# A change to a kernel

A Trainium2 kernel in raw Bass. Each change is traced through the code before it is run; then its result is given, and at the end why.

## The inputs

The reference program's inputs, by name, type and shape:

~~~text
L0_attn_hidden_states: float32 [2, 1024, 256]
L0_attn_Wq: float32 [2048, 256]
L0_attn_Wk: float32 [2048, 256]
L0_attn_Wv: float32 [2048, 256]
L0_attn_conv_q: float32 [2048, 4]
L0_attn_conv_k: float32 [2048, 4]
L0_attn_conv_v: float32 [2048, 4]
L0_attn_A_log: float32 [16]
L0_attn_dt_bias: float32 [2048]
L0_attn_Wsv: float32 [128, 128]
L0_attn_Wb1: float32 [32, 3]
L0_attn_bb1: float32 [32]
L0_attn_Wb2: float32 [1, 32]
L0_attn_bb2: float32 [1]
L0_attn_Wa1: float32 [32, 3]
L0_attn_ba1: float32 [32]
L0_attn_Wa2: float32 [1, 32]
L0_attn_ba2: float32 [1]
L0_attn_Wg1: float32 [128, 256]
L0_attn_Wg2: float32 [2048, 128]
L0_attn_bg2: float32 [2048]
L0_attn_norm_w: float32 [128]
L0_attn_Wo: float32 [256, 2048]
L0_ffn_w1: float32 [704, 256]
L0_ffn_w2: float32 [704, 256]
L0_ffn_w3: float32 [256, 704]
L1_attn_Wq: float32 [2048, 256]
L1_attn_Wk: float32 [512, 256]
L1_attn_Wv: float32 [512, 256]
L1_attn_Wo: float32 [256, 2048]
L1_attn_bo: float32 [256]
L1_ffn_w_gate_up: float32 [2048, 256]
L1_ffn_w_down: float32 [256, 1024]
L2_attn_wq: float32 [256, 256]
L2_attn_bq: float32 [256]
L2_attn_wk: float32 [256, 32]
L2_attn_bk: float32 [32]
L2_attn_wv: float32 [256, 32]
L2_attn_bv: float32 [32]
L2_attn_wo: float32 [256, 256]
L2_attn_bo: float32 [256]
L2_ffn_gate_weight: float32 [16, 256]
L2_ffn_fc_up_blocks_scale: float32 [16, 16, 128]
L2_ffn_fc_up_global_scale: float32 [1]
L2_ffn_fc_down_blocks_scale: float32 [16, 8, 256]
L2_ffn_fc_down_global_scale: float32 [1]
L2_ffn_fc_up_qweights: int32 [16, 256, 128]
L2_ffn_fc_down_qweights: int32 [16, 128, 256]
L3_attn_qkv_w: float32 [6144, 256]
L3_attn_out_w: float32 [256, 2048]
L3_attn_gate_w: float32 [2048, 256]
L3_attn_norm_w: float32 [2048]
L3_ffn_router_w: float32 [8, 256]
L3_ffn_w_gate: float32 [8, 256, 176]
L3_ffn_w_up: float32 [8, 256, 176]
L3_ffn_w_down: float32 [8, 176, 256]
L3_ffn_sw_gate: float32 [256, 704]
L3_ffn_sw_up: float32 [256, 704]
L3_ffn_sw_down: float32 [704, 256]
L3_ffn_shared_gate_w: float32 [256]
~~~

## The kernel

This version passes the check below. Parts that the changes do not touch are left out, as marked.

~~~python
from contextlib import ExitStack
import math
import numpy as np
import concourse.bass as bass
from concourse import mybir
ALU = mybir.AluOpType
ACT = mybir.ActivationFunctionType
F32 = mybir.dt.float32
I32 = mybir.dt.int32
AX = mybir.AxisListType.X
ds = bass.ds
P = 128
B, S, D = 2, 1024, 256
# ... lines 14 to 16 left out
NG = B * S // GRP
class Resident:
    pass
class Chain:
    def __init__(self, eng, sem, base):
        self.eng, self.sem, self.base, self.n, self.at = eng, sem, base, 0, {}
# ... lines 23 to 31 left out
    def link(self, instruction):
        self.need(self.did(instruction))
# ... lines 34 to 38 left out
def stage_semaphores(nc, c, prefix):
    held = []
    def sem(name):
        held.append(nc.alloc_semaphore(prefix + name))
        return held[-1]
# ... lines 44 to 48 left out
def store_output(nc, T, out):
    with nc.semaphore("stored") as stored, nc.Block() as block:
# ... lines 51 to 63 left out
TINY = 1e-10
W_Q, W_K, W_V, W_CONV, W_DT, W_A, W_BG = 0, 256, 512, 768, 780, 781, 782
W_O, W_G2, W_END = 783, 1039, 1167
def unit(t, off):
    return t - off if 0 <= t - off < NU0 else None
def delta_attention(nc, T, ins):
    with ExitStack() as c:
        sb = lambda n, s: c.enter_context(nc.sbuf_tensor("d_" + n, s, F32))
        sem = stage_semaphores(nc, c, "d_")
# ... lines 73 to 84 left out
        qkv = sb("qkv", [P, 3, 3, GRP])
# ... lines 86 to 100 left out
        TB, TT, Tm = sb("TB", [P, 2, P]), sb("TT", [P, 2, GRP]), sb("Tm", [P, GRP // 2])
        Xs = sb("Xs", [P, GRP // 2])
        khat, R, Dl = sb("khat", [P, GRP]), sb("R", [P, GRP]), sb("Dl", [P, GRP])
        St = sb("St", [P, 2, P])
        osq, og = sb("osq", [P, GRP]), sb("og", [P, 2, GRP])
        LAG = 4
        ms, rr = sb("ms", [P, NC]), sb("rr", [P, NC])
        psum = lambda n, s: c.enter_context(nc.psum_tensor("d_" + n, s, F32))
        fr = psum("fr", [P, 4, GRP])
        lpd, xy, ca, co = psum("lpd", [P, GRP]), psum("xy", [P, GRP]), psum("ca", [P, GRP]), psum("co", [P, GRP])
        tot_at = [2 * GRP - (2 * GRP >> lv) for lv in range(LV + 1)]
        xn, sq = T.f0w.rearrange("p a b -> p (a b)")[:, 0:NT * D].rearrange("p (t d) -> p t d", d=D), vtok[:].rearrange("p a (b d) -> p a b d", d=D)
        sq = sq.rearrange("p (g a) b d -> p g (a b) d", g=2)
        mean, var, rstd = sb("mean", [P, NG, NC]), sb("var", [P, NG, NC]), sb("rstd", [P, NG, NC])
        x_loaded = [sem(f"x_loaded{g}") for g in range(NG)]
        centred, squared, var_ready, rstd_ready = sem("centred"), sem("squared"), sem("var_ready"), sem("rstd_ready")
        xn_ready, turned, copied, filled = sem("xn_ready"), sem("turned"), sem("copied"), sem("filled")
        ORDER = [0, 2, 1, 3]
        turn_into = lambda i: ((lpd, xy), (ca, co))[i % 2]
        group = lambda t, g: t[:, g * NC:(g + 1) * NC]
        const_loaded, consts_set, tail_set = sem("const_loaded"), sem("consts_set"), sem("tail_set")
        loaded = [sem("loaded0"), sem("loaded1")]
# ... lines 123 to 129 stand in the diff
        beta_exp, rb_ready, al_mm, z_ready, rb_mm, mz_ready = sem("beta_exp"), sem("rb_ready"), sem("al_mm"), sem("z_ready"), sem("rb_mm"), sem("mz_ready")
        ez_ready, sp_ready, w_exp, w_ready, kq1_ready, dg_mm = sem("ez_ready"), sem("sp_ready"), sem("w_exp"), sem("w_ready"), sem("kq1_ready"), sem("dg_mm")
        diag_ready, out_spread, tt5_ready, tt6_ready, kh_mm, s0_ready = sem("diag_ready"), sem("out_spread"), sem("tt5_ready"), sem("tt6_ready"), sem("kh_mm"), sem("s0_ready")
        tg_mm, osq_ready, og_ready, ss_mm, ms_ready, ms_last = sem("tg_mm"), sem("osq_ready"), sem("og_ready"), sem("ss_mm"), sem("ms_ready"), sem("ms_last")
        rr_ready, yo_mm = sem("rr_ready"), sem("yo_mm")
        conv_k = {i: sem(f"conv_k_{i}") for i in (2,)}
        conv_q = {i: sem(f"conv_q_{i}") for i in (2,)}
        conv_v = {i: sem(f"conv_v_{i}") for i in (2,)}
        ezs_ready = {i: sem(f"ezs_ready_{i}") for i in (0, 2)}
        p_mm = {i: sem(f"p_mm_{i}") for i in (0, 1, 2, 3, 4, 5, 6)}
        masked = {i: sem(f"masked_{i}") for i in (0, 1, 2, 3, 4, 6)}
        scaled_kF = {i: sem(f"scaled_kF_{i}") for i in (0, 2, 4, 5, 6)}
        scaled_kq = {i: sem(f"scaled_kq_{i}") for i in (1, 3)}
        x_mm = {i: sem(f"x_mm_{i}") for i in (1, 2, 3, 4, 5, 6)}
        xs_ready = {i: sem(f"xs_ready_{i}") for i in (1, 2, 3, 4, 5, 6)}
        y_mm = {i: sem(f"y_mm_{i}") for i in (1, 2, 3, 4, 5)}
        tm_ready = {i: sem(f"tm_ready_{i}") for i in (2, 3, 4)}
        yt_mm = {i: sem(f"yt_mm_{i}") for i in (5, 6)}
        w_mm = {i: sem(f"w_mm_{i}") for i in (0, 1, 2, 3)}
        r_ready = {i: sem(f"r_ready_{i}") for i in (0, 1, 2, 3)}
        dl_mm = {i: sem(f"dl_mm_{i}") for i in (0, 1, 2, 3)}
        dl_ready = {i: sem(f"dl_ready_{i}") for i in (0, 1, 2, 3)}
# ... lines 152 to 172 left out
        TURNS = NU0 + 7
        with nc.Block() as block:
            @block.sync
            def _(sp):
# ... lines 177 to 193 left out
                for i in range(F0):
                    sp.dma_start(T.f0w[:, i], ins["f0w"][i]).then_inc(next_loaded, 16)
            @block.tensor
            def _(pe):
# ... lines 198 to 239 left out
                for t in range(TURNS):
# ... lines 241 to 347 left out
                    if (u := unit(t, 4)) is not None:
                        pe.wait_ge(kq1_ready, u + 1)
                        products(u, 0).then_inc(p_mm[0], 1)
                        for j in range(NC):
                            for r in range(NB):
                                last = nc.tensor.matmul(fr[band(r), 2, j * BW:(j + 1) * BW], kF[:, u % 2, blk(j, r)], qkv[:, u % 3, 0, blk(j, r)],
# ... lines 354 to 389 left out
                    if (u := unit(t, 4)) is not None:
                        pe.wait_ge(masked[1], u + 1)
                        in_blocks(0, low_b(1), Tb(1), range(NB), 0, 0).then_inc(x_mm[1], 1)
                    if (u := unit(t, 5)) is not None:
                        pe.wait_ge(r_ready[1], u + 1)
                        nc.tensor.matmul(ca[:, 0:P], TT[:, u % 2, ch_(1)], R[:, ch_(1)], start=True, stop=True).then_inc(dl_mm[1], 1)
                    if (u := unit(t, 4)) is not None:
                        pe.wait_ge(xs_ready[1], u + 1)
                        in_blocks(P, Xb, Tb(0), range(NB), 0, 0).then_inc(y_mm[1], 1)
                    if (u := unit(t, 2)) is not None:
                        if u == 0:
                            turn_group(2)
                            turn_group(3)
                            pe.wait_ge(const_loaded, 112)
                            pe.wait_ge(copied, KD * NG)
                            for i, bank in enumerate((lpd, xy, ca, co)):
                                for kd in range(KD):
                                    nc.tensor.matmul(bank[:], wg1[:, kd], T.xnT[:, kd, i * GRP:(i + 1) * GRP], start=(kd == 0), stop=(kd == KD - 1))
                    if (u := unit(t, 4)) is not None:
                        pe.wait_ge(scaled_kq[1], u + 1)
                        products(u, 2).then_inc(p_mm[2], 1)
                    if (u := unit(t, 5)) is not None:
# ... lines 412 to 425 stand in the diff
                    if (u := unit(t, 4)) is not None:
                        pe.wait_ge(masked[2], u + 1)
                        in_blocks(0, low_b(2), Tb(1), range(NB), 0, 0).then_inc(x_mm[2], 1)
                        pe.wait_ge(scaled_kF[2], u + 1)
                        products(u, 3).then_inc(p_mm[3], 1)
                    if (u := unit(t, 5)) is not None:
                        nc.tensor.matmul(co[:, ch_(1)], Dl[:, ch_(1)], MA[:, 2 + u % 2, ch_(1)], start=False, stop=True)
                        pe.wait_ge(r_ready[2], u + 1)
                        nc.tensor.matmul(ca[:, 0:P], TT[:, u % 2, ch_(2)], R[:, ch_(2)], start=True, stop=True).then_inc(dl_mm[2], 1)
                        nc.tensor.matmul(co[:, ch_(2)], St[:, u % 2], kq[:, u % 2, 1, ch_(2)], start=True, stop=False)
                    if (u := unit(t, 3)) is not None:
                        pe.wait_ge(a1_ready, u + 1)
                        for j in range(NC):
                            last = nc.tensor.transpose(fr[:, 1, ch_(j)], a1[:, j:j + 1].to_broadcast([P, P]), T.ident[:])
                        last.then_inc(al_mm, 1)
                    if (u := unit(t, 5)) is not None:
                        pe.wait_ge(dl_ready[2], u + 1)
                        nc.tensor.matmul(ca[:, 0:P], khat[:, ch_(2)], Dl[:, ch_(2)], start=True, stop=True).then_inc(s_mm[2], 1)
                    if t == TURNS - 2:
                        pe.wait_ge(next_summed, 1)
                        nc.tensor.matmul(fr[:, 0, 0:3], T.ones[:], T.f0sums[:, F0], start=True, stop=True).then_inc(next_mm, 1)
            @block.scalar
            def _(act):
# ... lines 449 to 458 left out
                square_group(1)
                spread_group(0)
                for t in range(TURNS):
                    if (u := unit(t, 4)) is not None:
                        if u >= 2:
                            act.wait_ge(og_ready, u - 1)
                        act.wait_ge(tg_mm, u + 1)
                        nc.scalar.activation(tg[:, u % 2], fr[:, 1, :], ACT.Tanh, bias=bgh[:, head(u) % 2], scale=0.5)
                    if (u := unit(t, 2)) is not None:
                        if u >= 2:
                            act.wait_ge(early_added, n_second(u))
                        if first(u):
                            act.wait_ge(conv_q[2], u + 1)
                        nc.scalar.activation(qkv[:, u % 3], qkv[:, u % 3], ACT.Silu).then_inc(silu, 1)
                    if (u := unit(t, 4)) is not None:
                        act.wait_ge(x_mm[1], u + 1)
                        nc.scalar.activation(Xs[:, 0:P], xy[:, 0:P], ACT.Copy).then_inc(xs_ready[1], 1)
                    if (u := unit(t, 5)) is not None:
                        act.wait_ge(dl_mm[1], u + 1)
                        nc.scalar.activation(Dl[:, ch_(1)], ca[:, 0:P], ACT.Copy).then_inc(dl_ready[1], 1)
                    if (u := unit(t, 3)) is not None:
# ... lines 480 to 492 stand in the diff
                        nc.scalar.activation(Xs[:, 0:P], xy[:, 0:P], ACT.Copy).then_inc(xs_ready[2], 1)
                    if (u := unit(t, 5)) is not None:
                        act.wait_ge(dl_mm[2], u + 1)
                        nc.scalar.activation(Dl[:, ch_(2)], ca[:, 0:P], ACT.Copy).then_inc(dl_ready[2], 1)
                    if (u := unit(t, 2)) is not None:
                        ch.after("err_sq", u)
                        nc.scalar.activation(sqs[:, 5], sqs[:, 5], ACT.Abs)
                        act.wait_ge(cross_ready, u + 1)
                        nc.scalar.activation(sqs[:, 2], fr[:, 3, :], ACT.Square).then_inc(vh_sq, 1)
                        if u < 2:
                            act.wait_ge(vt_mm, u + 1)
                        nc.scalar.activation(vtok[:, u % 4], fr[:, 0, :], ACT.Copy)
                    if (u := unit(t, 0)) is not None:
                        if u % 4 == 0:
                            act.wait_ge(*w_loaded(u))
                            nc.scalar.activation(negA[:, head(u) % 2], w_of(u)[:, W_A:W_A + 1], ACT.Exp)
                    if (u := unit(t, 3)) is not None:
                        act.wait_ge(z_ready, u + 1)
                        ch.did(nc.scalar.activation(ez[:], z[:], ACT.Abs, bias=w_of(u)[:, W_DT:W_DT + 1]), "ez_abs", u)
                    if (u := unit(t, 1)) is not None:
                        if u % 4 == 0:
# ... lines 514 to 547 left out
                    if (u := unit(t, 1)) is not None:
                        if u == 2:
                            act.wait_ge(proj_k, u + 1)
                        nc.scalar.activation(qkv[:, u % 3, 1], fr[:, 0, :], ACT.Copy, scale=tap(u, 1, 3)).then_inc(evac_k, 1)
# ... lines 552 to 573 left out
                    if (u := unit(t, 1)) is not None:
                        if u == 2:
                            act.wait_ge(proj_v, u + 1)
                        nc.scalar.activation(qkv[:, u % 3, 2], fr[:, 1, :], ACT.Copy, scale=tap(u, 2, 3)).then_inc(evac_v, 1)
# ... lines 578 to 598 left out
                    if (u := unit(t, 1)) is not None:
                        if u < 3:
                            act.wait_ge(proj_q, u + 1)
                        nc.scalar.activation(qkv[:, u % 3, 0], fr[:, 0, :], ACT.Copy, scale=tap(u, 0, 3)).then_inc(evac_q, 1)
# ... lines 603 to 619 left out
            def _(pool):
# ... lines 621 to 629 left out
                ch.link(nc.gpsimd.memset(pick[:], 0.0))
# ... lines 631 to 652 left out
                for t in range(TURNS):
# ... lines 654 to 698 left out
                    if (u := unit(t, 2)) is not None:
                        pool.wait_ge(w_ready, u + 1)
                        nc.gpsimd.tensor_tensor(kq[:, u % 2, 0], qkv[:, u % 3, 1], tot[:, u % 2, 0:GRP], ALU.mult)
# ... lines 702 to 710 left out
                    if (u := unit(t, 5)) is not None:
# ... lines 712 to 716 left out
                        nc.gpsimd.tensor_tensor(rr[:], ms[:], T.mhalf[:, 0:1].to_broadcast([P, NC]), ALU.pow).then_inc(rr_ready, 1)
# ... lines 718 to 739 left out
            def _(dve):
# ... lines 741 to 743 left out
                def convolve(u, x, i):
                    into = qkv[:, u % 3, x, 3 - i:]
# ... lines 746 to 754 left out
                def centre_group(i):
                    g = ORDER[i]
                    dve.wait_ge(x_loaded[g], 16 if i else 32)
                    ch.link(nc.vector.tensor_reduce(mean[:, g], group(T.x, g), AX, ALU.add))
                    ch.link(nc.vector.tensor_scalar(mean[:, g], mean[:, g], 1.0 / D, None, ALU.mult))
# ... lines 760 to 770 left out
                for t in range(TURNS):
# ... lines 772 to 795 left out
                    if (u := unit(t, 4)) is not None:
                        dve.wait_ge(w_exp, u + 1)
                        nc.vector.tensor_scalar(tot[:, u % 2, 0:GRP], tot[:, u % 2, 0:GRP], TINY, -TINY, ALU.add, ALU.add).then_inc(w_ready, 1)
# ... lines 799 to 820 left out
                    if (u := unit(t, 2)) is not None:
# ... lines 822 to 826 left out
                        dve.wait_ge(evac_v, u + 1)
# ... lines 828 to 830 left out
                    if (u := unit(t, 3)) is not None:
                        dve.wait_ge(norms_ready, u + 1)
                        ch.did(nc.vector.reciprocal(iu[:, 0], iu[:, 0]), "norms_inv", u)
# ... lines 834 to 839 left out
                    if (u := unit(t, 4)) is not None:
                        dve.wait_ge(rb_mm, u + 1)
                        nc.vector.tensor_tensor(kF[:, u % 2], qkv[:, u % 3, 1], fr[:, 2, :], ALU.mult)
# ... lines 843 to 845 left out
                    if (u := unit(t, 4)) is not None:
                        if u >= NU0 - 1:
                            dve.wait_ge(w_ready, u + 1)
                        nc.vector.tensor_tensor(kq[:, u % 2, 1], qkv[:, u % 3, 0], tot[:, u % 2, 0:GRP], ALU.mult).then_inc(kq1_ready, 1)
# ... lines 850 to 890 left out
                            dve.wait_ge(s_mm[0], u + 1)
                            nc.vector.tensor_copy(St[:, u % 2], ca[:, 0:P]).then_inc(s0_ready, 1)
                        if not first(u):
                            dve.wait_ge(s_mm[0], u + 1)
                            nc.vector.scalar_tensor_tensor(St[:, u % 2], St[:, u % 2], tot[:, u % 2, tot_at[LV]:tot_at[LV] + 1], ca[:, 0:P], ALU.mult, ALU.add).then_inc(s_ready[0], 1)
                    if (u := unit(t, 2)) is not None:
                        if not first(u):
                            dve.wait_ge(conv_q[2], u + 1)
                            nc.vector.tensor_tensor(qkv[:, u % 3, :, 0:3], qkv[:, u % 3, :, 0:3], esum[:], ALU.add).then_inc(early_added, 1)
                    if (u := unit(t, 3)) is not None:
                        dve.wait_ge(hid_silu, u + 1)
                        ch.did(nc.vector.scalar_tensor_tensor(hid3[:], hid[:], 1.0, bc(mlp[:, 4], 1, NC), ALU.mult, ALU.mult), "hid_w", u)
                    if (u := unit(t, 4)) is not None:
                        ch.did(nc.vector.tensor_tensor(c3(TB[:, 0]), bc(eye[:], 1, NC), c3(MB[:, 0]), ALU.subtract), "tt0_ready", u)
                        ch.after("tt0_ready", u)
                        nc.vector.transpose(TB[:, 1], TB[:, 0])
                        dve.wait_ge(p_mm[1], u + 1)
                        mask(u, 1).then_inc(masked[1], 1)
                    if (u := unit(t, 3)) is not None:
                        nc.vector.reciprocal(ik[:], st[:, u % 2, 0])
                    if (u := unit(t, 5)) is not None:
                        dve.wait_ge(w_mm[1], u + 1)
# ... lines 913 to 918 stand in the diff
                        if u >= NU0 - 2:
                            dve.wait_ge(yo_mm, u + 1)
                        xt = T.x[:, tok(u) // P + 2, :]
                        nc.vector.scalar_tensor_tensor(xt, fr[:, 2 + 2 // 2, (2 % 2) * D:(2 % 2 + 1) * D], rr[:, 2:2 + 1], xt, ALU.mult, ALU.add)
                    if (u := unit(t, 3)) is not None:
                        if u == 0:
                            ch.after("hid_w", u)
                        ch.did(nc.vector.tensor_reduce(ba[:], hid3[:].rearrange("p c (m j) -> p c m j", m=2), AX, ALU.add), "ba_ready", u)
                    if (u := unit(t, 7)) is not None:
                        xt = T.x[:, tok(u) // P + 3, :]
                        nc.vector.scalar_tensor_tensor(xt, fr[:, 2 + 3 // 2, (3 % 2) * D:(3 % 2 + 1) * D], rr[:, 3:3 + 1], xt, ALU.mult, ALU.add)
# ... lines 930 to 939 stand in the diff
                    if (u := unit(t, 5)) is not None:
                        dve.wait_ge(s_mm[1], u + 1)
                        nc.vector.scalar_tensor_tensor(St[:, u % 2], St[:, u % 2], tot[:, u % 2, tot_at[LV] + 1:tot_at[LV] + 1 + 1], ca[:, 0:P], ALU.mult, ALU.add).then_inc(s_ready[1], 1)
                    if (u := unit(t, 4)) is not None:
                        ch.after("tb_ready[1]", u)
                        nc.vector.transpose(TB[:, 1], TB[:, 0])
                        if u == 0:
                            dve.wait_ge(p_mm[2], u + 1)
# ... lines 948 to 954 stand in the diff
                        dve.wait_ge(w_mm[2], u + 1)
# ... lines 956 to 963 stand in the diff
                    if (u := unit(t, 7)) is not None:
                        xt = T.x[:, tok(u) // P + 0, :]
                        nc.vector.scalar_tensor_tensor(xt, fr[:, 2 + 0 // 2, (0 % 2) * D:(0 % 2 + 1) * D], rr[:, 0:0 + 1], xt, ALU.mult, ALU.add)
                    if (u := unit(t, 3)) is not None:
                        ch.after("be_1", u)
                        nc.vector.reciprocal(be[:], be[:])
                    if (u := unit(t, 2)) is not None:
                        nc.vector.tensor_tensor(sqs[:, 6], fr[:, 3, :], qkv[:, u % 3, 2], ALU.mult).then_inc(cross_ready, 1)
                    if (u := unit(t, 4)) is not None:
                        dve.wait_ge(p_mm[3], u + 1)
                        mask(u, 3).then_inc(masked[3], 1)
                    if (u := unit(t, 3)) is not None:
                        dve.wait_ge(al_mm, u + 1)
                        nc.vector.tensor_tensor(z[:], qkv[:, u % 3, 1], fr[:, 1, :], ALU.mult).then_inc(z_ready, 1)
                    if (u := unit(t, 5)) is not None:
                        dve.wait_ge(s_mm[2], u + 1)
                        nc.vector.scalar_tensor_tensor(St[:, u % 2], St[:, u % 2], tot[:, u % 2, tot_at[LV] + 2:tot_at[LV] + 2 + 1], ca[:, 0:P], ALU.mult, ALU.add).then_inc(s_ready[2], 1)
                    if (u := unit(t, 4)) is not None:
                        dve.wait_ge(y_mm[2], u + 1)
                        ch.did(nc.vector.tensor_tensor(TB[:, 0], TB[:, 0], xy[:, P:2 * P], ALU.subtract), "tb_ready[2]", u)
                        ch.after("tb_ready[2]", u)
                        nc.vector.transpose(TB[:, 1], TB[:, 0]).then_inc(tm_ready[2], 1)
# ... lines 986 to 994 left out
                    if (u := unit(t, 7)) is not None:
                        xt = T.x[:, tok(u) // P + 1, :]
                        nc.vector.scalar_tensor_tensor(xt, fr[:, 2 + 1 // 2, (1 % 2) * D:(1 % 2 + 1) * D], rr[:, 1:1 + 1], xt, ALU.mult, ALU.add).then_inc(y_read[1], 1)
# ... lines 998 to 1009 left out
                    if (u := unit(t, 5)) is not None:
                        dve.wait_ge(w_mm[3], u + 1)
                        nc.vector.scalar_tensor_tensor(R[:, ch_(3)], vtok[:, u % 4, ch_(3)], pw[:, u % 3, 0, 3:3+1], ca[:, 0:P], ALU.mult, ALU.subtract).then_inc(r_ready[3], 1)
                    if (u := unit(t, 4)) is not None:
                        ch.after("tb_ready[3]", u)
                        nc.vector.transpose(TB[:, 1], TB[:, 0]).then_inc(tm_ready[3], 1)
                    if (u := unit(t, 3)) is not None:
                        if u == 0:
                            ch.after("poly", u)
                        dve.wait_ge(ezs_ready[0], u + 1)
                        ch.did(factor(0), "factor[0]", u)
                        ch.after("factor[0]", u)
                        ch.did(factor(1), "factor[1]", u)
                    if TURNS - 6 <= t < TURNS - 2:
                        dve.wait_ge(next_loaded, 16 * F0)
                        if t < TURNS - 3:
                            for i in range(2 * (t - TURNS + 6), 2 * (t - TURNS + 6) + 2):
                                if i == F0 - 1:
                                    ch.did(nc.vector.tensor_reduce(T.f0sums[:, i, 0:2], T.f0w[:, i, 0:D].rearrange("p (k h f) -> p h k f", k=KD, h=2), mybir.AxisListType.XY, ALU.add, apply_absolute_value=True))
                                    ch.did(nc.vector.tensor_reduce(T.f0sums[:, i, 2:3], T.f0w[:, i, D:2 * D], AX, ALU.add, apply_absolute_value=True))
                                    continue
                                ch.did(nc.vector.tensor_reduce(T.f0sums[:, i], T.f0w[:, i].rearrange("p (a f) -> p a f", a=3), AX, ALU.add, apply_absolute_value=True))
# ... lines 1032 to 1043 stand in the diff
    TOTAL = NG * NTL
    HALF = NTL - 1 if half else None
    up_of = lambda t: D if t == HALF else up_cols
    TURN = min(5, NTL - 1)
    with ExitStack() as c:
        sb = lambda n, s: c.enter_context(nc.sbuf_tensor(name + n, s, F32))
        psum = lambda n, s: c.enter_context(nc.psum_tensor(name + n, s, F32))
        sem = stage_semaphores(nc, c, name)
        EARLY = early.tiles if early is not None else 0
        later = sb("ws", [P, NTL - EARLY, up_cols + D]) if NTL > EARLY and not ternary else None
        ws_of = lambda t: T.f0w[:, t] if ternary else early.ws[:, t] if t < EARLY else later[:, t - EARLY]
        later_qs = c.enter_context(nc.sbuf_tensor(name + "qs", [P, NTL - EARLY, up_cols + D], I32)) if raw is not None else None
        qs_of = lambda t: None if raw is None else later_qs[:, t - EARLY]
        gs = early.gs if raw is not None else None
        act1, hid = sb("act1", [P, 2, GRP]), sb("hid", [P, 3, GRP])
        xn, sq = sb("xn", [P, NC, D]), sb("sq", [P, NC, D])
        mean, var, rstd = sb("mean", [P, NC]), sb("var", [P, NC]), sb("rstd", [P, NC])
        pg, py = psum("pg", [P, 2, parts, GRP]), psum("py", [P, 2, GRP])
        flip = psum("flip", [P, 2, GRP]) if out is None else None
        spread_rows, gates, gates_stored, shared_row = spread if spread is not None else (None,) * 4
        later_gates = sb("gate", [P, 4 - len(early.gates), GRP]) if spread is not None and len(early.gates) < 4 else None
        gate = early.gates + [later_gates[:, i] for i in range(4 - len(early.gates))] if spread is not None else None
        shared = sb("shared", [P, 2, GRP]) if shared_row is not None else None
        loaded = None if ternary else [early.loaded[t] if t < EARLY else sem(f"loaded{t}") for t in range(NTL)]
        prepared, expanded, stored, summed, sum_mm = (sem("prepared"), sem("expanded"), sem("stored"),
# ... lines 1069 to 1077 left out
        with nc.Block() as block:
            @block.sync
            def _(sp):
# ... lines 1081 to 1095 left out
                for t in range(0 if ternary else NTL):
# ... lines 1097 to 1113 left out
            def _(pe):
# ... lines 1115 to 1131 left out
                for n in range(TOTAL):
                    g, t = divmod(n, NTL)
                    if g == 0:
                        if prepare is not None and t < EARLY:
                            pe.wait_ge(early.prepared, t + 1)
                        elif prepare is not None:
                            pe.wait_ge(prepared, t + 1 - EARLY)
# ... lines 1139 to 1156 left out
            def _(act):
                func = {"sigmoid": ACT.Sigmoid, "silu": ACT.Silu, "relu2": ACT.Relu}[kind]
# ... lines 1159 to 1188 left out
            def _(dve):
                ch = Chain(dve, dve_steps, 0)
                def add(g):
                    dve.wait_ge(y_part, (g + 1) * NTL)
                    for h in range(2):
                        xt = T.x[:, g * NC + 2 * h:g * NC + 2 * h + 2, :]
                        last = nc.vector.tensor_tensor(xt, py[:, h].rearrange("p (j d) -> p j d", j=2), xt, ALU.add)
                    last.then_inc(added, 1)
                def centre(g):
                    xt = T.x[:, g * NC:(g + 1) * NC, :]
                    dve.wait_ge(added, g + 1)
                    ch.link(nc.vector.tensor_reduce(mean[:], xt, AX, ALU.add))
                    ch.link(nc.vector.tensor_scalar(mean[:], mean[:], 1.0 / D, None, ALU.mult))
                    if g:
                        dve.wait_ge(turned, KD * g)
                    nc.vector.tensor_tensor(xn[:], xt, bc(mean[:], 2, D), ALU.subtract).then_inc(centred, 1)
                def spread_of(g):
                    dve.wait_ge(squared, g + 1)
                    ch.link(nc.vector.tensor_reduce(var[:], sq[:], AX, ALU.add))
# ... lines 1208 to 1211 left out
                if prepare is not None:
                    for t in range(EARLY, 2):
                        if not ternary:
                            dve.wait_ge(loaded[t], 16 if raw is None else 32)
                        prepare(ch, t, ws_of(t), qs_of(t), gs).then_inc(prepared, 1)
                for n in range(TOTAL):
                    g, t = divmod(n, NTL)
                    if prepare is not None and g == 0 and t + 2 < NTL:
                        if not ternary:
                            dve.wait_ge(loaded[t + 2], 16 if raw is None else 32)
                        prepare(ch, t + 2, ws_of(t + 2), qs_of(t + 2), gs).then_inc(prepared, 1)
# ... lines 1223 to 1227 left out
                    if spread is not None:
# ... lines 1229 to 1235 left out
                        ch.link(nc.vector.tensor_tensor(h, a1, over[lo:], ALU.mult))
# ... lines 1237 to 1253 left out
QT = S // P
RISE = [7, 0, 6, 1, 5, 2, 4, 3]
def causal_attention(nc, T, ins):
    with ExitStack() as c:
        sb = lambda n, s: c.enter_context(nc.sbuf_tensor("c_" + n, s, F32))
        sem = stage_semaphores(nc, c, "c_")
# ... lines 1260 to 1271 left out
        sc, tp, po, py = psum("sc", [P, 2, 2, GRP]), psum("tp", [P, 2, GRP]), psum("po", [P, GRP]), psum("py", [P, GRP])
# ... lines 1273 to 1304 left out
        with nc.Block() as block:
            @block.sync
            def _(sp):
# ... lines 1308 to 1318 left out
                for t in range(T.f1.tiles):
# ... lines 1320 to 1474 left out
            def _(dve):
                ch = Chain(dve, dve_steps, 0)
                xt = T.x[:, (NG - 1) * NC:]
                ch.link(nc.vector.tensor_reduce(mean[:], xt, AX, ALU.add))
                ch.link(nc.vector.tensor_scalar(mean[:], mean[:], 1.0 / D, None, ALU.mult))
                nc.vector.tensor_tensor(xn[:], xt, bc(mean[:], 2, D), ALU.subtract).then_inc(centred, 1)
                dve.wait_ge(squared, 1)
                ch.link(nc.vector.tensor_reduce(var[:], sq[:], AX, ALU.add))
# ... lines 1483 to 1495 left out
                def add(n):
# ... lines 1497 to 1500 left out
                    xt = T.x[:, batch(n // QT) * QT + tile(n), :]
                    nc.vector.scalar_tensor_tensor(xt, py[:, 0:D], rinv[:, n % 4:n % 4 + 1], xt, ALU.mult, ALU.add).then_inc(added, 1)
# ... lines 1503 to 1505 left out
                for n in range(STEPS):
# ... lines 1507 to 1509 left out
                    nc.vector.reciprocal(rinv[:, n % 4:n % 4 + 1], rsum[:, n % 4:n % 4 + 1]).then_inc(rec, 1)
# ... lines 1511 to 1515 left out
def two_best(nc, ch, E, p, rest, key, sel, both, top, tot, order, weights, floor, parts=(0, 1, 2, 3)):
    TTS = lambda o, a, b, op: ch.link(nc.vector.tensor_tensor(o, a, b, op))
    def pick():
        ch.link(nc.vector.tensor_reduce(top[:], rest[:], AX, ALU.max))
        TTS(key[:], rest[:], bc(top[:], 2, E), ALU.is_equal)
        TTS(key[:], key[:], bc(order[:, 16 - E:16], 1, NT), ALU.mult)
        ch.link(nc.vector.tensor_reduce(top[:], key[:], AX, ALU.max))
        TTS(sel[:], key[:], bc(top[:], 2, E), ALU.is_equal)
    if 0 in parts:
        ch.link(nc.vector.tensor_reduce(tot[:], p[:], AX, ALU.add))
        ch.link(nc.vector.reciprocal(tot[:], tot[:]))
        TTS(p[:], p[:], bc(tot[:], 2, E), ALU.mult)
        ch.link(nc.vector.tensor_copy(rest[:], p[:]))
    if 1 in parts:
        pick()
        ch.link(nc.vector.tensor_copy(both[:], sel[:]))
        ch.link(nc.vector.tensor_scalar(sel[:], sel[:], 2.0, None, ALU.mult))
# ... lines 1533 to 1536 left out
    if 3 in parts:
        TTS(p[:], p[:], both[:], ALU.mult)
        ch.link(nc.vector.tensor_reduce(tot[:], p[:], AX, ALU.add))
        if floor:
            ch.link(nc.vector.tensor_scalar(tot[:], tot[:], floor, None, ALU.add))
        ch.link(nc.vector.reciprocal(tot[:], tot[:]))
# ... lines 1543 to 1546 left out
def rotary_attention(nc, T, ins):
    with ExitStack() as c:
        sb = lambda n, s: c.enter_context(nc.sbuf_tensor("r_" + n, s, F32))
        sem = stage_semaphores(nc, c, "r_")
# ... lines 1551 to 1565 left out
        lg, e1, p, key, sel, both = [sb(n, [P, NT, E2]) for n in ("lg", "e1", "p", "key", "sel", "both")]
# ... lines 1567 to 1609 left out
        for use in range(2 * NT):
# ... lines 1611 to 1632 left out
        with nc.Block() as block:
            @block.sync
            def _(sp):
                sp.dma_start(bo[:], ins["b2o"]).then_inc(late_loaded, 16)
                sp.dma_start(T.f2.gs[:], ins["gs"]).then_inc(T.f2.gs_loaded, 16)
                for t in range(T.f2.tiles):
# ... lines 1639 to 1820 left out
            def _(act):
# ... lines 1822 to 1876 left out
                ch.link(nc.scalar.activation(e1[:], lg[:], ACT.Abs))
                ch.link(nc.scalar.activation(e1[:], e1[:], ACT.Exp, scale=-1.0))
# ... lines 1879 to 1909 left out
            def _(dve):
# ... lines 1911 to 1925 left out
                def late_centre():
                    xt = T.x[:, (NG - 1) * NC:]
                    ch.link(nc.vector.tensor_reduce(mean[:], xt, AX, ALU.add))
                    ch.link(nc.vector.tensor_scalar(mean[:], mean[:], 1.0 / D, None, ALU.mult))
                    nc.vector.tensor_tensor(xn[:], xt, bc(mean[:], 2, D), ALU.subtract).then_inc(late_centred, 1)
                def late_variance():
                    dve.wait_ge(late_squared, 1)
                    ch.link(nc.vector.tensor_reduce(var[:], sq[:], AX, ALU.add))
# ... lines 1934 to 1959 left out
                def normalise(t):
# ... lines 1961 to 1963 left out
                    nc.vector.reciprocal(rinv[:, t % 2], otok[:, t % 2, :, D2]).then_inc(inverted, 1)
# ... lines 1965 to 1968 left out
                for s in range(ALL):
# ... lines 1970 to 1984 left out
                    if s == 8:
                        dve.wait_ge(softplus_ready, 1)
                        ch.link(nc.vector.tensor_scalar(lg[:], lg[:], 0.0, None, ALU.min))
                        ch.link(nc.vector.tensor_tensor(lg[:], lg[:], e1[:], ALU.subtract))
                        ch.link(nc.vector.tensor_reduce(top[:], lg[:], AX, ALU.max))
# ... lines 1990 to 1999 left out
                for t in range(T.f2.tiles):
                    dve.wait_ge(T.f2.loaded[t], 32)
                    dequantise(nc, ch, T.f2.ws[:, t], T.f2.qs[:, t], T.f2.gs).then_inc(T.f2.prepared, 1)
# ... lines 2003 to 2007 left out
def decay_attention(nc, T, ins):
    with ExitStack() as c:
        sb = lambda n, s: c.enter_context(nc.sbuf_tensor("e_" + n, s, F32))
        sem = stage_semaphores(nc, c, "e_")
# ... lines 2012 to 2027 left out
        lg, e1, p, key, sel, both = [sb(n, [P, NT, E3]) for n in ("lg", "e1", "p", "key", "sel", "both")]
# ... lines 2029 to 2034 left out
        py = c.enter_context(nc.psum_tensor("e_py", [P, 2, GRP], F32))
# ... lines 2036 to 2053 left out
        with nc.Block() as block:
# ... lines 2055 to 2246 left out
            def _(dve):
                ch = Chain(dve, dve_steps, 0)
                def late_centre():
                    xt = T.x[:, (NG - 1) * NC:]
                    ch.link(nc.vector.tensor_reduce(mean[:], xt, AX, ALU.add))
                    ch.link(nc.vector.tensor_scalar(mean[:], mean[:], 1.0 / D, None, ALU.mult))
                    nc.vector.tensor_tensor(xn[:], xt, bc(mean[:], 2, D), ALU.subtract).then_inc(late_centred, 1)
                def late_variance():
                    dve.wait_ge(late_squared, 1)
                    ch.link(nc.vector.tensor_reduce(var[:], sq[:], AX, ALU.add))
# ... lines 2257 to 2260 left out
                for n in range(N + 2):
# ... lines 2262 to 2277 left out
                    if n < N:
                        dve.wait_ge(loaded[n % 3], 16 * (n // 3) + 16)
                        dve.wait_ge(pj_read, 4 * n + 2)
                        nc.vector.tensor_scalar(qkT[:, n % 2], qkT[:, n % 2], TINY, -TINY, ALU.add, ALU.add).then_inc(rounded, 1)
# ... lines 2282 to 2284 left out
                        nc.vector.tensor_scalar(v[:, n % 2], v[:, n % 2], TINY, -TINY, ALU.add, ALU.add).then_inc(v_ready, 1)
# ... lines 2286 to 2299 left out
                        nc.vector.tensor_scalar(kvd[:, n % 2], kvd[:, n % 2], TINY, -TINY, ALU.add, ALU.add).then_inc(kvd_ready, 1)
# ... lines 2301 to 2324 left out
                    if u >= 0 and u % NU3 == NU3 - 1:
# ... lines 2326 to 2328 left out
                        for k in range(4):
                            xt = T.x[:, gu * 4 + k, :]
                            last = nc.vector.scalar_tensor_tensor(xt, py[:, k // 2, (k % 2) * D:(k % 2 + 1) * D], rms[:, k:k + 1], xt, ALU.mult, ALU.add)
# ... lines 2332 to 2338 left out
                    if n == ROUTE + 1:
                        ch.need(ch.n)
                        ch.link(nc.vector.tensor_reduce(top[:], lg[:], AX, ALU.max))
# ... lines 2342 to 2346 left out
                    if n == ROUTE + 7:
                        dve.wait_ge(shared_ready, 1)
                        ch.link(nc.vector.tensor_scalar(T.g3[:, E3], zs[:], 0.5, 0.5, ALU.mult, ALU.add))
                        dve.sem_inc(gates_ready, 1)
def build_program(nc, ins, out, stages):
    with ExitStack() as c:
        sb = lambda n, s: c.enter_context(nc.sbuf_tensor(n, s, F32))
        T = Resident()
        T.x, T.xnT = sb("x_res", [P, NT, D]), sb("xnT", [P, KD, B * S])
        T.ident, T.ones, T.mhalf = sb("ident", [P, P]), sb("ones", [P, P]), sb("mhalf", [P, 1])
        T.ins = ins
        T.ternary = sb("ternary", [P, 3])
        T.g2, T.g3 = sb("g2", [P, E2, NT]), sb("g3", [P, E3 + 1, NT])
        T.w2 = T.g2[:].rearrange("p e t -> p t e")
        T.w3 = T.g3[:, 0:E3].rearrange("p e t -> p t e")
        T.out = out
        T.gates3 = nc.dram_tensor("gates3", (E3 + 1, B * S), F32).ap()
        T.gates_stored = nc.alloc_semaphore("gates_stored")
        T.gates2 = nc.dram_tensor("gates2", (E2, B * S), F32).ap()
        T.gates2_stored = nc.alloc_semaphore("gates2_stored")
        hand = sb("hand", [P, HAND])
        def part(at, *dims):
            flat = hand[:, at:at + math.prod(dims)]
# ... lines 2370 to 2376 stand in the diff
        T.r_consts = []
        for dims in ((KD, W2), (W2,), (QT, D2), (QT, D2), (KD, E2), (E2,)):
            T.r_consts.append(part(at, *dims))
            at += math.prod(dims)
        T.r_consts.append(part(11 * D, KD, D))
        T.f2.tiles = 1
        T.f2.ws, T.f2.qs = part(at, 1, 2 * D), part(at + 2 * D, 1, 2 * D).bitcast(I32)
        T.f2.gates, T.f2.gs = [part(at + 4 * D, GRP)], part(at + 6 * D, 2)
        early = c.enter_context(ExitStack())
        T.f0w, T.f0sums = [early.enter_context(nc.sbuf_tensor(n, s, F32)) for n, s in (("f0w", [P, F0, 3 * D]), ("f0sums", [P, F0 + 1, 3]))]
        for name, stage in STAGES:
            if name == "l0f":
                T.c_consts = nc.alloc_semaphore("c_consts")
                T.c_head_loaded = [nc.alloc_semaphore(f"c_head_loaded{i}") for i in range(3)]
                T.c_group_loaded = [nc.alloc_semaphore(f"c_group_loaded{i}") for i in range(2)]
            if name == "l1a":
                T.f1.loaded = [nc.alloc_semaphore(f"f1_loaded{t}") for t in range(2)]
            if name == "l1f":
                T.r_loaded, T.r_late_loaded = nc.alloc_semaphore("r_loaded"), nc.alloc_semaphore("r_late_loaded")
            if name == "l2a":
                T.f2.loaded = [nc.alloc_semaphore(f"f2_loaded{t}") for t in range(1)]
                T.f2.gate_loaded = [nc.alloc_semaphore("f2_gate_loaded0")]
                T.f2.prepared, T.f2.gs_loaded = nc.alloc_semaphore("f2_early_prepared"), nc.alloc_semaphore("f2_gs_loaded")
            if name == "l2f":
                T.e_wts = sb("e_wts", [P, 3, E_END])
                T.e_loaded = [nc.alloc_semaphore(f"e_loaded{i}") for i in range(3)]
            if name == "l3a":
                T.f3.tiles = 17
                T.f3.ws, gate = sb("f3ws", [P, 17, 3 * D]), sb("f3gate", [P, 4, GRP])
                T.f3.gates = [gate[:, i] for i in range(4)]
                T.f3.loaded = [nc.alloc_semaphore(f"f3_loaded{t}") for t in range(17)]
                T.f3.gate_loaded = [nc.alloc_semaphore(f"f3_gate_loaded{i}") for i in range(4)]
# ... lines 2409 to 2418 left out
def quantise(nc, T, ch, t, w):
    if t == F0 - 1:
        w = w[:, 0:2 * D]
        both = w[:, 0:D].rearrange("p (k h f) -> p h k f", k=KD, h=2)
        pieces = [both[:, 0], both[:, 1], w[:, D:2 * D]]
    else:
        pieces = [w[:, a * D:(a + 1) * D] for a in range(3)]
    for a, piece in enumerate(pieces):
        ch.did(nc.vector.tensor_scalar(piece, piece, T.ternary[:, a:a + 1], MAGIC, ALU.mult, ALU.add))
    ch.need(ch.n)
    ch.link(nc.vector.tensor_scalar(w, w, -MAGIC, 1.0, ALU.add, ALU.min))
    return nc.vector.tensor_scalar(w, w, -1.0, None, ALU.max)
def ffn0(nc, T, ins):
    feed_forward(nc, T, "f0", F0, "sigmoid", None, prepare=lambda ch, t, w, q, gs: quantise(nc, T, ch, t, w), ternary=True, norms=NG - 1, half=True, early=T.f0,
                 ahead=[(T.c_wkv0, ins["wkv1"][0], T.c_group_loaded[0]), (T.c_wqo0, ins["wqo1"][0], T.c_head_loaded[0]),
                        (T.c_bias, ins["bo1"], T.c_consts)])
def ffn1(nc, T, ins):
    feed_forward(nc, T, "f1", 8, "silu", ins["f1w"], norms=NG - 1, early=T.f1,
                 ahead=[(dst, ins[name], arrived) for dst, name, arrived in zip(
                     T.r_consts, ("w2qkv", "b2qkv", "sin", "cos", "gate2", "order", "w2o"), [T.r_loaded] * 4 + [T.r_late_loaded] * 3)])
def dequantise(nc, ch, w, q, gs):
    ch.link(nc.vector.scalar_tensor_tensor(w, q, -8.0, w, ALU.add, ALU.mult))
# ... lines 2441 to 2452 left out
def ffn3(nc, T, ins):
    feed_forward(nc, T, "f3", 17, "silu", ins["f3w"], spread=(experts_of, T.gates3, T.gates_stored, E3), out=T.out, half=True, early=T.f3)
# ... lines 2455 to 2467 left out
def layout(v):
# ... lines 2469 to 2493 left out
    def by_tile_of(up, down):
# ... lines 2495 to 2499 left out
        tiles = np.concatenate(turned + [fill(down).reshape(n, P, D)], 2)
        if F % P == P // 2:
            both = np.concatenate([m[-1, 0:P // 2] for m in rows])
            tiles[-1] = 0.0
            tiles[-1, :, 0:D] = both.transpose(2, 1, 0).reshape(P, D)
            tiles[-1, P // 2:, D:2 * D] = down[-(P // 2):]
        return tiles
    on_all = lambda r: np.broadcast_to(r, (P,) + r.shape)
    f["f0w"] = by_tile_of([l0("w1"), l0("w2")], l0("w3").T)
# ... lines 2509 to 2545 left out
    both = lambda experts, shared: np.concatenate([l3f(experts).transpose(0, 2, 1).reshape(-1, D), l3f(shared).T])
# ... lines 2547 to 2560 left out
~~~

## The check

Each version is built for the chip and then run in the instruction-level simulator with its race detector on. The run must end, and the outputs must be finite and agree with the reference within bounds. A version can fail by a data race, a semaphore race, a deadlock, NaN or inf, wrong values, a read of memory that it has not written, or a refusal by the build. The simulator fills memory that was never written with NaN and refuses most reads of bytes that still belong to an earlier tile.

## Change 1, to the kernel above

~~~diff
--- before.py
+++ after.py
@@ -123,7 +123,7 @@
         next_loaded, next_summed, next_mm = sem("next_loaded"), sem("next_summed"), sem("next_mm")
         act_steps, pool_steps, dve_steps = sem("act_steps"), sem("pool_steps"), sem("dve_steps")
         proj_k, evac_k, proj_q, tail_q, evac_q, proj_v = sem("proj_k"), sem("evac_k"), sem("proj_q"), sem("tail_q"), sem("evac_q"), sem("proj_v")
-        evac_v, early_added, silu, round_k, round_v, round_q = sem("evac_v"), sem("early_added"), sem("silu"), sem("round_k"), sem("round_v"), sem("round_q")
+        evac_v, early_added, silu = sem("evac_v"), sem("early_added"), sem("silu")
         vt_mm, vh_mm, err_ready, cross_ready, vh_sq, stat_mm = sem("vt_mm"), sem("vh_mm"), sem("err_ready"), sem("cross_ready"), sem("vh_sq"), sem("stat_mm")
         stat_read, sT_mm, st_sums, sums_ready, norms_ready, s3_ready = sem("stat_read"), sem("sT_mm"), sem("st_sums"), sem("sums_ready"), sem("norms_ready"), sem("s3_ready")
         wo_ready, eq_ready, hid_ready, hid_silu, beta_in, a1_ready = sem("wo_ready"), sem("eq_ready"), sem("hid_ready"), sem("hid_silu"), sem("beta_in"), sem("a1_ready")
@@ -412,14 +412,14 @@
                         pe.wait_ge(dl_ready[1], u + 1)
                         nc.tensor.matmul(ca[:, 0:P], khat[:, ch_(1)], Dl[:, ch_(1)], start=True, stop=True).then_inc(s_mm[1], 1)
                     if (u := unit(t, 2)) is not None:
-                        pe.wait_ge(round_k, u + 1)
+                        pe.wait_ge(silu, u + 1)
                         nc.tensor.matmul(fr[:, 3, :], wsv[:], qkv[:, u % 3, 1], start=True, stop=True).then_inc(vh_mm, 1)
                     if (u := unit(t, 5)) is not None:
                         pe.wait_ge(s_ready[1], u + 1)
                         nc.tensor.matmul(ca[:, 0:P], kq[:, u % 2, 0, ch_(2)], St[:, u % 2], start=True, stop=True).then_inc(w_mm[2], 1)
                     if (u := unit(t, 2)) is not None:
                         if u < 3:
-                            pe.wait_ge(round_v, u + 1)
+                            pe.wait_ge(silu, u + 1)
                         for j in range(NC):
                             last = nc.tensor.transpose(fr[:, 0, ch_(j)], qkv[:, u % 3, 2, ch_(j)], T.ident[:])
                         last.then_inc(vt_mm, 1)
@@ -480,13 +480,13 @@
                         act.wait_ge(beta_in, u + 1)
                         nc.scalar.activation(be[:], bx[:], ACT.Exp, scale=-1.0).then_inc(beta_exp, 1)
                     if (u := unit(t, 2)) is not None:
-                        act.wait_ge(round_k, u + 1)
+                        act.wait_ge(silu, u + 1)
                         nc.scalar.activation(sqs[:, 0], qkv[:, u % 3, 1], ACT.Square)
-                        act.wait_ge(round_v, u + 1)
+                        act.wait_ge(silu, u + 1)
                         nc.scalar.activation(sqs[:, 1], qkv[:, u % 3, 2], ACT.Square)
                         act.wait_ge(err_ready, u + 1)
                         ch.did(nc.scalar.activation(sqs[:, 3], sqs[:, 5], ACT.Square), "err_sq", u)
-                        act.wait_ge(round_q, u + 1)
+                        act.wait_ge(silu, u + 1)
                         nc.scalar.activation(sqs[:, 4], qkv[:, u % 3, 0], ACT.Square)
                     if (u := unit(t, 4)) is not None:
                         act.wait_ge(x_mm[2], u + 1)
@@ -913,6 +913,12 @@
                         nc.vector.scalar_tensor_tensor(R[:, ch_(1)], vtok[:, u % 4, ch_(1)], pw[:, u % 3, 0, 1:1+1], ca[:, 0:P], ALU.mult, ALU.subtract).then_inc(r_ready[1], 1)
                     if (u := unit(t, 3)) is not None:
                         nc.vector.reciprocal(iu[:, 1], pw[:, u % 3, 4])
+                    if t == TURNS - 1:
+                        dve.wait_ge(next_mm, 1)
+                        ch.link(nc.vector.tensor_scalar(T.ternary[:], fr[:, 0, 0:3], 1.0 / (704 * D), 1e-8, ALU.mult, ALU.add))
+                        ch.link(nc.vector.reciprocal(T.ternary[:], T.ternary[:]))
+                        for i in range(T.f0.tiles):
+                            quantise(nc, T, ch, i, T.f0w[:, i]).then_inc(T.f0.prepared, 1)
                     if (u := unit(t, 7)) is not None:
                         if u >= NU0 - 3:
                             dve.wait_ge(rr_ready, u + 1)
@@ -930,10 +936,6 @@
                     if (u := unit(t, 3)) is not None:
                         ch.after("ba_ready", u)
                         nc.vector.tensor_scalar(bx[:], ba[:, :, 0], mb2[:, 0:1], -87.0, ALU.add, ALU.max).then_inc(beta_in, 1)
-                    if (u := unit(t, 2)) is not None:
-                        dve.wait_ge(silu, u + 1)
-                        nc.vector.tensor_scalar(qkv[:, u % 3, 1], qkv[:, u % 3, 1], TINY, -TINY, ALU.add, ALU.add).then_inc(round_k, 1)
-                        nc.vector.tensor_scalar(qkv[:, u % 3, 2], qkv[:, u % 3, 2], TINY, -TINY, ALU.add, ALU.add).then_inc(round_v, 1)
                     if (u := unit(t, 4)) is not None:
                         dve.wait_ge(y_mm[1], u + 1)
                         ch.did(nc.vector.tensor_tensor(TB[:, 0], TB[:, 0], xy[:, P:2 * P], ALU.subtract), "tb_ready[1]", u)
@@ -948,7 +950,7 @@
                         mask(u, 2).then_inc(masked[2], 1)
                     if (u := unit(t, 2)) is not None:
                         if u < 2:
-                            dve.wait_ge(round_v, u + 1)
+                            dve.wait_ge(silu, u + 1)
                         dve.wait_ge(vh_mm, u + 1)
                         nc.vector.tensor_tensor(sqs[:, 5], fr[:, 3, :], qkv[:, u % 3, 2], ALU.subtract).then_inc(err_ready, 1)
                     if (u := unit(t, 5)) is not None:
@@ -956,8 +958,6 @@
                         nc.vector.scalar_tensor_tensor(R[:, ch_(2)], vtok[:, u % 4, ch_(2)], pw[:, u % 3, 0, 2:2+1], ca[:, 0:P], ALU.mult, ALU.subtract).then_inc(r_ready[2], 1)
                     if (u := unit(t, 3)) is not None:
                         nc.vector.scalar_tensor_tensor(a1[:], ba[:, :, 1], mb2[:, 1:2], iu[:, 1], ALU.add, ALU.mult).then_inc(a1_ready, 1)
-                    if (u := unit(t, 2)) is not None:
-                        nc.vector.tensor_scalar(qkv[:, u % 3, 0], qkv[:, u % 3, 0], TINY, -TINY, ALU.add, ALU.add).then_inc(round_q, 1)
                     if (u := unit(t, 3)) is not None:
                         dve.wait_ge(beta_exp, u + 1)
                         ch.did(nc.vector.tensor_scalar(be[:], be[:], 1.0, None, ALU.add), "be_1", u)
@@ -1032,12 +1032,6 @@
                         else:
                             ch.need(ch.n)
                             nc.vector.tensor_reduce(T.f0sums[:, F0], T.f0sums[:, 0:F0].rearrange("p t a -> p a t"), AX, ALU.add).then_inc(next_summed, 1)
-                    if t == TURNS - 1:
-                        dve.wait_ge(next_mm, 1)
-                        ch.link(nc.vector.tensor_scalar(T.ternary[:], fr[:, 0, 0:3], 1.0 / (704 * D), 1e-8, ALU.mult, ALU.add))
-                        ch.link(nc.vector.reciprocal(T.ternary[:], T.ternary[:]))
-                        for i in range(T.f0.tiles):
-                            quantise(nc, T, ch, i, T.f0w[:, i]).then_inc(T.f0.prepared, 1)
 def feed_forward(nc, T, name, NTL, kind, w, half=False, spread=None, prepare=None, raw=None, ternary=False, out=None, norms=NG, ahead=(), early=None):
     parts = 1 if kind == "relu2" else 2
     up_cols = parts * D
@@ -2370,7 +2364,7 @@
             return flat if len(dims) == 1 else flat.rearrange("p (a b) -> p a b", a=dims[0])
         T.c_wkv0, T.c_wqo0, T.c_bias = part(0, 2 * D), part(2 * D, 2 * D), part(4 * D, D)
         T.f0, T.f1, T.f2, T.f3 = Resident(), Resident(), Resident(), Resident()
-        T.f0.tiles, T.f0.prepared = 2, nc.alloc_semaphore("f0_early_prepared")
+        T.f0.tiles, T.f0.prepared = 1, nc.alloc_semaphore("f0_early_prepared")
         T.f1.tiles = 2
         T.f1.ws = part(5 * D, 2, 3 * D)
         W2, at = D + 2 * G2 * D2, 0
~~~

### Trace

1. The diff, in order.
 - Semaphores `round_k`, `round_v`, `round_q` are deleted.
 - PE: the `vh_mm` matmul into `fr[:, 3, :]` and the `vt_mm` transposes into `fr[:, 0]` wait on `silu`.
 - ACT: the squares into `sqs` 0, 1 and 4 wait on `silu`.
 - DVE: the `t == TURNS - 1` quantise block moves to before the unit-7 additions.
 - DVE: the k and v roundings of `qkv`, with their `silu` wait, go.
 - DVE: the `err_ready` subtraction waits on `silu` for u < 2.
 - DVE: the q rounding goes, and the old quantise block is deleted at the end of the turn.
 - `T.f0.tiles` goes from 2 to 1.

2. Values without the rounding. The removed operation was `TINY, -TINY, ALU.add, ALU.add` with 1e-10, which moves a value by about one fp32 step at 1e-10. Could its absence change results? The raw Silu output is finite and differs by far less than any plausible bound. No operand dtype changes, since `qkv` is F32 throughout.

3. Does `silu` still cover each reader of the new `qkv`? ACT writes with `activation(qkv[:, u % 3], qkv[:, u % 3], ACT.Silu).then_inc(silu, 1)`, so unit u gives value u+1. PE waits `silu, u + 1` before `vh_mm`; for u >= 3 the transposes follow that wait in the same PE turn. DVE waits `vh_mm, u + 1`, which follows from it, before reading `qkv[:, u % 3, 2]`. ACT waits on its own increment, issued earlier in its stream, so there is no hang. The read-after-write side is closed.

4. What else did `round_k` carry to ACT? It also said that DVE had reached that place in turn t. ACT writes `sqs[:, 0]`, whose previous reader is the statistics matmul. Just above, ACT still waits `beta_in, u + 1` for unit t-3, and DVE increments `beta_in` directly before the place of the removed rounding. For t >= 3 that hands ACT the same DVE progress; at t = 2 there is no earlier unit. For `round_q`, ACT still waits `err_ready`, and afterwards `cross_ready`. ACT's later `evac_k` into slot (t-1)%3, the slot of unit t-4, follows those waits, hence follows DVE's `kF` and `kq` reads. This side holds.

5. What else did `round_k` carry to PE? The write is `nc.tensor.matmul(fr[:, 3, :], wsv[:], qkv[:, u % 3, 1], ...)`. `fr` is `[P, 4, GRP]`, and the code uses it as four regions; region 3 spans `GRP` columns. Its other printed DVE readers in the same turn are at unit 7:
 - k=2: `fr[:, 2 + 2 // 2, 0:D]`, region 3, columns 0 to 255;
 - k=3: `fr[:, 2 + 3 // 2, D:2*D]`, region 3, columns 256 to 511;
 - k=0 and k=1: region 2.
 The order on DVE is r_ready[1], k=2, k=3, beta_in, (old) round_k. The k=2 and k=3 operations have no `then_inc`; only k=1 has one, `y_read[1]`. So in the old code `round_k` at value u+1 told PE that both region-3 reads had been passed on DVE.

6. Numbers. With D=256 and the 2·D columns per region, GRP is 512, so NG is 4. The printed `head` uses four units a head and `head(u) % 2`; two heads of 128 rows would make NU0 = 8. At t = 7, unit 2 is u = 5 and unit 7 is u = 0; at t = 9 they are 7 and 2. Both exist in turns 7, 8 and 9. At t = 2 to 6 there is no unit 7.

7. Does another PE wait replace the lost edge? Walk PE in turn 7 up to the matmul:
 - `masked[1]`: DVE, before `w_mm[1]`, earlier than the additions;
 - `r_ready[1]`, value 3: DVE, the operation just before the unit-7 additions;
 - `xs_ready[1]`: ACT, from `x_mm[1]`;
 - `scaled_kq[1]`: producer left out; no printed DVE line between `r_ready[1]` and the k=3 read increments it;
 - `dl_ready[1]`: ACT, from `dl_mm[1]`, which needs only `r_ready[1]`;
 - `silu`, value 6: ACT, early in its turn, needing `early_added`, which DVE increments before the additions.
 None of the printed ones lies after the k=3 read.

8. The schedule at t = 7. DVE completes R[1] and increments `r_ready[1]`. PE runs the `dl_mm[1]` matmul, ACT copies Dl, PE runs `s_mm[1]`, then starts the region-3 matmul, since `silu` is already 6. Meanwhile DVE runs `reciprocal(iu[:, 1], ...)`, then k=2 and k=3 reading `fr[:, 3]`. Nothing makes PE's write wait for them. The matmul has `start=True`, so a write first would destroy the projected output still to be added to `T.x`. The Trainium skill's PSUM page says a TensorE write and a VectorE read of one bank and quadrant at once raise a collision, and that the engines need a semaphore there. So the suspicion stands as a real unordered pair.

9. The other PE edge, `round_v` before the transposes into `fr[:, 0]`: previous DVE readers of region 0 would need left-out lines. Nothing is claimed.

10. The moved quantise block. `next_mm` comes at PE turn TURNS - 2, after `next_summed` at TURNS - 3, so the wait in turn TURNS - 1 has its increment already due. It reads `fr[:, 0, 0:3]`; the unit-7 additions after it use regions 2 and 3. No cycle arises.

11. `T.f0.tiles` = 1. The loop quantises one tile; ffn0 gets EARLY = 1, prepares `range(EARLY, 2)` = tile 1 and then t+2 onwards, and PE waits `prepared, t + 1 - EARLY` for t >= 1. Tile 1 gives value 1. The counts agree.

12. Weighing. Values, read-after-write, ACT ordering and ffn0 counts hold on the printed lines. The removal of the k rounding takes away the only printed edge between DVE's unit-7 reads of `fr[:, 3]` and PE's `vh_mm` write from turn 7 on. A race detector should report this pair before any value comparison. The remaining doubt is a left-out edge through `scaled_kq[1]`.

Verdict before the run: it fails with a data race (chance of passing: 8 in 100).

### Result

The version failed with a data race.

~~~text
PsumBankConflict: PSUM bank conflict (core 0): PE WRITE(d_fr) and the earlier DVE READ(d_fr) both use PSUM bank 3, partitions 0-31, and nothing orders them: the earlier instruction is DVE instruction #286 and engine PE is only synchronized with DVE instructions through #282.
Prior Instruction I-32704 : DVE TensorScalarPtr out=[dt.float32@x_res_set+768:[[4096, 128], [1, 256]]] in=[dt.float32@d_fr_set+1792:[[2048, 128], [1, 256]], dt.float32@d_rr_set+3:[[4, 128], [1, 1]], dt.float32@x_res_set+768:[[4096, 128], [1, 256]]] op0=AluOpType.mult reverse0=False op1=AluOpType.add reverse1=False apply_transpose=False is_tensor_scalar_addr=False is_scalar_tensor_tensor=True is_tensor_tensor_scan=False negate_second_output=False 
Current Instruction I-1429 :  PE Matmult wait:S[d_silu]>=6 out=[dt.float32@d_fr_set+1536:[[2048, 128], [1, 512]]] in=[dt.float32@d_qkv_set+3584:[[4608, 128], [1, 512]], dt.float32@d_wsv_set:[[128, 128], [1, 128]]] start_tensor_calc=True stop_tensor_calc=True tile_size=(128, 128) tile_position=(0, 0)  update:S[d_vh_mm]++1
~~~

## Trying a fix

Step 8 names this fault: `wait:S[d_silu]>=6` is turn 7's `vh_mm` write, and the DVE read at `d_fr` offset 1792 is unit 0's k=3 addition. PE needs DVE progress past it. `beta_in` value `u` marks that point in the same turn.

~~~diff
--- before.py
+++ after.py
@@ -414,4 +414,6 @@
                     if (u := unit(t, 2)) is not None:
                         pe.wait_ge(silu, u + 1)
+                        if u:
+                            pe.wait_ge(beta_in, u)
                         nc.tensor.matmul(fr[:, 3, :], wsv[:], qkv[:, u % 3, 1], start=True, stop=True).then_inc(vh_mm, 1)
                     if (u := unit(t, 5)) is not None:
~~~

In turn t, `beta_in` reaches t - 2 after the k=3 read, so the wait from u = 5 on orders both region-3 reads before the matmul; the transposes follow it too. The removed `round_k` came right after `beta_in`, so no new cycle arises, and the counts run 1 to 63. At u = 0 no addition exists. What remains is a second lost edge in left-out lines, or a fault from the moved quantise block. Chance of passing: 85 in 100.

The patched version passed the check.

The pass confirms that the `beta_in` wait orders the pair, on the simulator only, as the patched version was not run on a chip. It cures the fault and keeps the roundings removed. At u = 1 to 4 the wait orders more than this pair needs; the same wait under `if u >= 5:` would cover the region-3 additions too, but it was not run. The moved quantise block and `T.f0.tiles` were not tested alone.

## Why change 1 failed

The deciding rule is in the Trainium skill's PSUM page: accesses by two engines to one bank and quadrant need a semaphore. Before the change `round_k` supplied it, because its increment stood after the unit-7 additions that read region 3 (k=2 and k=3) in DVE order. By that page, overlap on a chip raises `PSUM_COLLISION`, and the colliding read mostly gets wrong data; an earlier write would also destroy the output still to be added. No chip was run.

The trace in hindsight. The forecast before the run was right. Steps 5 to 8 decided it, and the message confirms their pair for k = 3.

Step 6 calls `head` printed, but its definition is left out; only uses such as `head(u) % 2` and tests such as `u % 4 == 0` are printed. It took NU0 = 8 partly from a guess, as the defining lines are left out; the 2048 rows of `L0_attn_Wq` make 16 heads of 128, so NU0 is 64; the failure at u = 5 needs only that units 0 to 5 exist. Step 7 puts the `r_ready[1]` operation just before the unit-7 additions, but `reciprocal(iu[:, 1], ...)` stands between them, as step 8 has it; the order that matters is unchanged. Step 7 left `scaled_kq[1]` open because its producer is left out; the result settles that no edge through it reached #286. Step 9's doubt about region 0 is settled for the patched version, where from u = 1 on the transposes also follow the new `beta_in` wait in PE order. Steps 10 and 11, on the moved block and `T.f0.tiles`, agree with that pass.

To carry over. When an elementwise step is removed and its waiters are moved to an earlier semaphore, list the accesses that stood before that step on its engine. Check that each still has an edge to the next conflicting access by another engine, counted in PSUM by bank and quadrant.
